# A change to a kernel

A Trainium2 kernel in raw Bass. Each change is traced through the code before it is run; then its result is given, and at the end why.

## The inputs

The reference program's inputs, by name, type and shape:

~~~text
L0_attn_x: float32 [4, 512, 256]
L0_attn_Wx: float32 [512, 256]
L0_attn_Wz: float32 [512, 256]
L0_attn_WB: float32 [8192, 256]
L0_attn_WC: float32 [8192, 256]
L0_attn_Wdt: float32 [64, 256]
L0_attn_Wlam: float32 [64, 256]
L0_attn_Wth: float32 [4096, 256]
L0_attn_A_log: float32 [64]
L0_attn_Bn_w: float32 [128]
L0_attn_Cn_w: float32 [128]
L0_attn_B_bias: float32 [64, 128]
L0_attn_C_bias: float32 [64, 128]
L0_attn_Wout: float32 [256, 512]
L0_ffn_Wr: float32 [64, 256]
L0_ffn_Wg: float32 [64, 256, 96]
L0_ffn_Wu: float32 [64, 256, 96]
L0_ffn_Wd: float32 [64, 96, 256]
~~~

## The kernel

This version passes the check below. Parts that the changes do not touch are left out, as marked.

~~~python
from contextlib import ExitStack
import numpy as np
import concourse.bass as bass
from concourse import mybir
F32 = mybir.dt.float32
F32R = mybir.dt.float32r
ALU = mybir.AluOpType
ACT = mybir.ActivationFunctionType
AX_X = mybir.AxisListType.X
P = 128
BATCH, SEQ, D = 4, 512, 256
SG = 2
# ... lines 13 to 20 left out
TT = SEQ // P
RT = SG * TT
NU = NT * SG
LAG = SG
NH, HP, NS = 64, 8, 128
NP = NH // 2
CL = 64
NC = SEQ // CL
DIN = NH * HP
KI = DIN // P
UN = 4
PW = 2 * HP
ROWW = 2 * SEQ + 32 * NC
BCW, THW = 4 * KD * P, KD * P
EPS_LN, EPS_NORM = 1e-5, 1e-6
MAGIC = 12582912.0
TWO_PI = 6.283185
class Signal:
    def __init__(self, every, ctx, nc, name, ahead=0, unit=1):
        self.sem, self.first, self.unit = ctx.enter_context(nc.semaphore(name)), 1 + ahead, unit
        every.append(self)
    def at(self, n):
        return n * self.unit + self.first
def split_matmul(e, dst, pairs, start, stop):
    n, c, ins = len(pairs) * 3, 0, None
    for (ah, al), (mh, ml) in pairs:
        for a, m in ((ah, mh), (al, mh), (ah, ml)):
            ins = e.matmul(dst, a, m, start=start and c == 0, stop=stop and c == n - 1,
# ... lines 49 to 51 left out
def build(nc, x_in, w_ffn, w_router, w_bc, w_th, w_x, w_z, w_dtl, w_dth, a_log, w_out, bias_in, norm_w_in,
          sel_ffn_in, ident_in, cst_in, out):
    with ExitStack() as ctx:
        signals = []
        def ev(name, ahead=0):
            return Signal(signals, ctx, nc, name, ahead)
# ... lines 58 to 61 left out
        bank = [ctx.enter_context(nc.psum_tensor(f"bank{i}", [P, SEQ], F32)) for i in range(8)]
        sb = sb_in(ctx)
# ... lines 64 to 67 left out
        std, rstd = sb("std", [P, TT]), sb("rstd", [P, TT])
        eps_ln, eps_nm, magic, half_pi = (sb(n, [P, 1]) for n in ("eps_ln", "eps_nm", "magic", "half_pi"))
# ... lines 70 to 73 left out
        CST = {}
        at_col = 0
        for n, w in (("shift_mask", SEQ), ("diag_mask", SEQ), ("last_row", 1), ("head_mask", 32 * (NC - 1)),
                     ("chunk_mask", P), ("row_sel", P), ("one_hot", P + 6)):
# ... lines 78 to 80 left out
        constant = lambda n: cst[:, CST[n][0]:CST[n][0] + CST[n][1]]
        row_sel = sb("row_sel", [P, P], F32R)
        one_hot = constant("one_hot")
        sel = sb("sel", [2 * GE, GT, P], F32R)
        with ExitStack() as ffn_ctx:
# ... lines 86 to 101 left out
            std1, rstd1 = sb("std1", [P, TT]), sb("rstd1", [P, TT])
        comb_dram = nc.dram_tensor("comb_dram", [NE, 2, SG, SEQ], F32R, kind="Internal").ap().bitcast(F32)
        attn_ctx = ctx
        sb = sb_in(attn_ctx)
        xbc = [sb(f"xbc{i}", [P, 4, SEQ]) for i in range(4)]
# ... lines 107 to 113 stand in the diff
        x1, x2 = sb("x1", [P, NH, TT, HP]), sb("x2", [P, NH, TT, HP])
# ... lines 115 to 121 stand in the diff
        dt_bc, al_bc = ([sb(f"{n}{i}", [P, SEQ]) for i in range(2)] for n in ("dt_bc", "al_bc"))
        end_bc = [sb(f"end_bc{i}", [P, 32 * NC]) for i in range(4)]
        rrow = sb("rrow", [P, 4, SEQ], F32R)
        wb_raw, th_raw = ([sb(f"{n}{i}", [P, w]) for i in range(2)] for n, w in (("wb_raw", BCW), ("th_raw", THW)))
# ... lines 126 to 131 left out
        bias = sb("bias", [P, NP, 4])
        norm_w = sb("norm_w", [P, 4])
        stdr = decay_t[0:8, :, :, :].rearrange("p k q a -> p (k q a)")
        rc_in, rc, rc_hi, rc_lo = sb("rc_in", [P, 32]), sb("rc", [P, 32]), sb("rc_hi", [P, 32], F32R), sb("rc_lo", [P, 32], F32R)
        dks = [xc[:, i, :] for i in range(2)]
        m1, m2 = sq[:, 0, :], sq[:, 1, :]
# ... lines 138 to 144 stand in the diff
        dect = rot[0][0:NH, 3, :]
        hrow = rot[1][0:NH, 0:3, :].rearrange("p a b -> p (a b)")[:, 0:ROWW]
        dtk = tmp[:, 0, :].rearrange("p (s t n) -> p s t n", s=2, t=TT)
        lamk = tmp[:, 1, :].rearrange("p (s t n) -> p s t n", s=2, t=TT)
        gam = tmp[:, 2, 0:TT * NH].rearrange("p (t n) -> p t n", t=TT)
        oml = tmp[:, 2, TT * NH:].rearrange("p (t n) -> p t n", t=TT)
        dlt = tmp[:, 3, 0:TT * NH].rearrange("p (t n) -> p t n", t=TT)
        coef = tmp[:, 3, TT * NH:].rearrange("p (t n) -> p t n", t=TT)
        silu_z = [sqt[:, 0, :], sqt[:, 1, :], sqs[:, 0, :], sqs[:, 1, :]]
        gated = rot[1]
        row_dram = nc.dram_tensor("row_dram", [NP, 2, ROWW], F32, kind="Internal").ap()
        rr_dram = [nc.dram_tensor(f"rr_dram{i}", [2, 8, SEQ], F32R, kind="Internal").ap().bitcast(F32) for i in range(2)]
# ... lines 157 to 159 left out
        e_init, e_phase = ev("e_init"), ev("e_phase")
        e_mean, e_xc, e_sq, e_var, e_std, e_rstd, e_xn, e_xh, e_xl = (
            ev(n) for n in "e_mean e_xc e_sq e_var e_std e_rstd e_xn e_xh e_xl".split())
        e_lg, e_sub, e_ex, e_chain, e_comb, e_ct, e_ch, e_cl = (
            ev(n) for n in "e_lg e_sub e_ex e_chain e_comb e_ct e_ch e_cl".split())
        e_hz = ev("e_hz")
        e_g, e_u, e_cb, e_down = ev("e_g"), ev("e_u"), ev("e_cb", 2 * GT), ev("e_down")
        e_silu, e_h1, e_h = ev("e_silu", 2), ev("e_h1", 2), ev("e_h", 2)
        e_hh, e_hl = ev("e_hh", LAG), ev("e_hl", LAG)
        e_wA, e_wP = ev("e_wA"), ev("e_wP")
        PHASES = 2 + SG
        e_xo = ev("e_xo")
# ... lines 172 to 179 left out
        e_rb = ev("e_rb")
        LN_TILES = [(xc, sq, xn, xh, xl, std, rstd, bank[2], bank[3]),
                    (xc1, sq1, xn1, xhs[1], xls[1], std1, rstd1, bank[4], bank[5])]
        def layernorm_pe(e, r, streams):
# ... lines 184 to 188 left out
            for r, x, xc, sq, xn, h, l, std, rstd, mb, vb in runs:
                e.wait_ge(e_sq.sem, e_sq.at(r + 1))
                for t in range(TT):
# ... lines 192 to 194 left out
            for r, x, xc, sq, xn, h, l, std, rstd, mb, vb in runs:
                e.wait_ge(e_rstd.sem, e_rstd.at(r + 1))
                for t in range(TT):
                    ins = e.matmul(mb[:, t * P:(t + 1) * P], rstd[:, t:t + 1].to_broadcast([P, P]), ident[:, :], start=True, stop=True)
                ins.then_inc(e_rb.sem, 1)
        def layernorm_dve(e, r, streams, between, f=None):
            runs = [(r + i, x) + LN_TILES[i] for i, x in enumerate(streams)]
            for r, x, xc, sq, xn, h, l, std, rstd, mb, vb in runs:
                e.wait_ge(e_mean.sem, e_mean.at(r + 1))
                for k in range(KD):
                    ins = e.tensor_tensor(xc[:, k, :], x(k), mb[:, :], ALU.subtract)
# ... lines 206 to 210 left out
            for r, x, xc, sq, xn, h, l, std, rstd, mb, vb in runs:
                e.wait_ge(e_rb.sem, e_rb.at(r + 1))
                for k in range(KD):
                    e.tensor_tensor(xn[:, k, 0:SEQ], xc[:, k, :], mb[:, :], ALU.mult).then_inc(e_xn.sem, 1)
            if f is None:
                return
            for s, (r, x, xc, sq, xn, h, l, std, rstd, mb, vb) in enumerate(runs):
                for k in range(KD):
                    e.wait_ge(e_xh.sem, e_xh.at(KD * (f * SG + s) + k + 1))
                    e.tensor_tensor(l[:, k, :], xn[:, k, 0:SEQ], h[:, k, :].bitcast(F32), ALU.subtract).then_inc(e_xl.sem, 1)
        def layernorm_act(e, r, streams, between, split=False):
            runs = [(r + i, x) + LN_TILES[i] for i, x in enumerate(streams)]
            for r, x, xc, sq, xn, h, l, std, rstd, mb, vb in runs:
                e.wait_ge(e_xc.sem, e_xc.at(r + 1))
                e.activation(sq[:, :, :], xc[:, :, :], ACT.Square).then_inc(e_sq.sem, 1)
            for r, x, xc, sq, xn, h, l, std, rstd, mb, vb in runs:
                e.wait_ge(e_var.sem, e_var.at(r + 1))
                e.activation(std[:, :], vb[:, 0:TT], ACT.Sqrt, bias=eps_ln[:, 0:1]).then_inc(e_std.sem, 1)
# ... lines 229 to 231 left out
            for r, x, xc, sq, xn, h, l, std, rstd, mb, vb in runs:
                for k in range(KD):
                    e.wait_ge(e_xn.sem, e_xn.at(KD * r + k + 1))
                    e.activation(h[:, k, :], xn[:, k, 0:SEQ], ACT.Copy).then_inc(e_xh.sem, 1)
        lgb, ctb = bank[0], [bank[1], bank[2]]
        def router_pe(e, s, r):
            e.wait_ge(e_xn.sem, e_xn.at(KD * (r + 1)))
            x = (xn, xn1)[s]
            for t in range(TT):
                for k in range(KD):
                    ins = e.matmul(lgb[:, (s * TT + t) * NE:(s * TT + t + 1) * NE], x[:, k, t * P:(t + 1) * P], wr_sb[:, k, :],
                                   start=k == 0, stop=k == KD - 1)
            ins.then_inc(e_lg.sem, 1)
        def comb_pe(e, f):
            e.wait_ge(e_comb.sem, e_comb.at(f + 1))
            e.nop(nofuse=True)
            for s in range(SG):
                for t in range(TT):
                    ins = e.transpose(ctb[s][0:NE, t * P:(t + 1) * P], comb[:, s * TT + t, :], ident[:, :])
            ins.then_inc(e_ct.sem, 1)
        CHAIN = 6
        def router_dve(e, f):
# ... lines 254 to 260 left out
            wide = lambda a: a[:, :].unsqueeze(2).to_broadcast([P, RT, NE])
            e.wait_ge(e_lg.sem, e_lg.at(SG * (f + 1)))
            step(e.tensor_reduce(lmax[:, :], logits, AX_X, ALU.max))
            e.tensor_tensor(lg[:, :, :], logits, wide(lmax), ALU.subtract).then_inc(e_sub.sem, 1)
# ... lines 265 to 272 left out
            step(e.scalar_tensor_tensor(wsel[:, :, :], rest[:, :, :], 0.0, ex[:, :, :], ALU.is_lt, ALU.mult))
            step(e.tensor_reduce(wsum[:, :], wsel[:, :, :], AX_X, ALU.add))
            step(e.reciprocal(wrec[:, :], wsum[:, :]))
            assert n[0] == CHAIN
            e.tensor_tensor(comb[:, :, :], wsel[:, :, :], wide(wrec), ALU.mult).then_inc(e_comb.sem, 1)
        def comb_dve(e, f):
            e.wait_ge(e_ch.sem, e_ch.at(f + 1))
            for s in range(SG):
                ins = e.tensor_tensor(comb_l[:, s, :], ctb[s][0:NE, :], comb_h[:, s, :].bitcast(F32), ALU.subtract)
# ... lines 282 to 316 left out
        def ffn_pe(e, f):
# ... lines 318 to 323 left out
            def group(g, G, it, first, last):
# ... lines 325 to 333 left out
                for i in range(GT):
                    if i == 0:
                        e.wait_ge(e_wP.sem, e_wP.at(GT * G + 2))
                    if i == 1:
                        e.wait_ge(e_wP.sem, e_wP.at(GT * G + 3))
                    start = first and g == 0 and i == 0
                    if start:
# ... lines 341 to 345 left out
                        for n in range(SG * KD):
                            e.matmul(bank[n][:, :], zero_w[:, :], xh[:, 0, :], start=True, stop=False, skip_group_check=True)
                        for s in range(SG):
                            down(2 * GT - 1, s)
                    for s in range(SG):
                        u = (G * GT + i) * SG + s
# ... lines 352 to 364 left out
        def ffn_start_act(e, f):
            e.wait_ge(a_wraw[0].sem, a_wraw[0].at(f * (NG // 2) + 1))
            for i in range(GT):
                e.activation(piece(w_hi[0], i), piece(w_raw[0], i), ACT.Copy).then_inc(e_wA.sem, 1)
        def ffn_act(e, f):
# ... lines 370 to 373 left out
            def group(g, G, it, first, last):
                for i in range(GT):
                    for s in range(SG):
                        u = (G * GT + i) * SG + s
# ... lines 378 to 386 left out
                        e.activation(h_hi[hslot(i, s)][:, :], hf[s][:, :], ACT.Copy).then_inc(e_hh.sem, 1)
                        if s or (last and g):
# ... lines 389 to 391 left out
                        if i < 2:
                            e.wait_ge(e_u.sem, e_u.at(SG * GT * G))
                        else:
                            e.wait_ge(e_down.sem, e_down.at(f * DOWNS + (it * 2 + g) * GT * SG + LAG))
                        e.activation(piece(w_hi[nx], i), piece(w_raw[nx], i), ACT.Copy).then_inc(e_wA.sem, 1)
            each_group(e, f, group)
        def ffn_pool(e, f):
            def lo(s, i):
                e.tensor_tensor(piece(w_lo[s], i), piece(w_raw[s], i), piece(w_hi[s], i).bitcast(F32), ALU.subtract).then_inc(e_wP.sem, 1)
# ... lines 401 to 403 left out
            def group(g, G, it, first, last):
                if not (last and g):
                    for i in range(GT):
                        e.wait_ge(e_wA.sem, e_wA.at(GT * (G + 1) + i + 1))
# ... lines 408 to 417 left out
        def ffn_dve(e, f):
            def group(g, G, it, first, last):
                for i in range(GT):
                    for s in range(SG):
                        u = (G * GT + i) * SG + s
                        e.wait_ge(e_silu.sem, e_silu.at(u + 1))
                        e.wait_ge(e_u.sem, e_u.at(u + 1))
                        e.tensor_tensor(h1[s][:, :], sg[s][:, :], up_bank[s][:, :], ALU.mult).then_inc(e_h1.sem, 1)
# ... lines 426 to 429 left out
                        e.tensor_tensor(hf[s][:, :], h1[s][:, :], gate_bank[s][:, :], ALU.mult).then_inc(e_h.sem, 1)
                        e.wait_ge(e_hh.sem, e_hh.at(u + 1))
                        e.tensor_tensor(h_lo[hslot(i, s)][:, :], hf[s][:, :],
                                                  h_hi[hslot(i, s)][:, :].bitcast(F32), ALU.subtract).then_inc(e_hl.sem, 1)
            each_group(e, f, group)
            e.wait_ge(e_down.sem, e_down.at((f + 1) * DOWNS))
            for s in range(SG):
                for m in range(KD):
                    ins = e.scalar_tensor_tensor(xs[:, s, m, :], acc(s, m)[:, :], 0.5, xs[:, s, m, :], ALU.mult, ALU.add)
# ... lines 439 to 442 left out
        def ffn_sp(e, f):
            def group(g, G, it, first, last):
                e.wait_ge(e_cb.sem, e_cb.at(SG * GT * (G - 1)))
# ... lines 446 to 448 left out
                if not last:
                    e.wait_ge(e_wP.sem, e_wP.at(GT * (G + 1)))
# ... lines 451 to 467 left out
        e_th, e_tu, e_cum = ev("e_th", 1), ev("e_tu"), ev("e_cum")
        e_rnd, e_nfr, e_afr, e_cs = ev("e_rnd"), ev("e_nfr"), ev("e_afr"), ev("e_cs")
        e_rB, e_rC, e_xb, e_xcc = ev("e_rB"), ev("e_rC", 2), ev("e_xb"), ev("e_xcc")
# ... lines 471 to 477 stand in the diff
        XBANK = [bank[0], bank[1]]
        SSB, YB = bank[2], bank[3]
        pair_w = lambda w, i, k: w[:, (i * KD + k) * P:(i * KD + k + 1) * P]
        xn_k = [xn[:, k, 0:SEQ] for k in range(KD)]
        y4 = lambda a: a.rearrange("p (k h d) -> p k h d", k=NC, h=2 * UN)
        xbanks = [bank[3], W[3], W[0], W[1]]
        def prep_pe(e, b, r):
# ... lines 485 to 489 left out
            for k in range(KD):
                ins = e.matmul(W[0][0:NH, :], wdth_sb[:, k, :], xn[:, k, 0:SEQ], start=k == 0, stop=k == KD - 1)
            for s in range(2):
                for t in range(TT):
                    for k in range(KD):
                        ins = e.matmul(W[1 + s][:, t * P:(t + 1) * P], xn[:, k, t * P + s:(t + 1) * P + s], wdtl_sb[:, k, :],
                                       start=k == 0, stop=k == KD - 1)
            ins.then_inc(e_p1.sem, 1)
# ... lines 498 to 508 stand in the diff
            for k in range(NC):
                ins = e.matmul(W[2][CL:P, k * CL:(k + 1) * CL], dect[:, k * CL:(k + 1) * CL], ident[0:NH, 0:NH],
                               start=True, stop=True)
            ins.then_inc(e_p5.sem, 1)
            A_pe(e, b * NP + 2, 2, b * (NP // 2) + 2)
        def prep_act(e, b):
            e.wait_ge(e_p1.sem, e_p1.at(b + 1))
            parts = ((sp_e[0:NH, 0, :], W[0][0:NH, :]), (tok(sp_e, 1), steps_of(0)), (tok(sp_e, 2), steps_of(1)))
# ... lines 517 to 524 left out
            e.activation(hm(sp_e), hm(sp_e), ACT.Exp, scale=-1.0)
            e.activation(tm(sp_e), tm(sp_e), ACT.Exp, scale=-1.0).then_inc(e_pc.sem, 1)
# ... lines 527 to 529 left out
            e.activation(neg_a[:, :], neg_a[:, :], ACT.Copy, scale=-1.0).then_inc(e_pc.sem, 1)
# ... lines 531 to 536 left out
            e.activation(alpha, dth, ACT.Exp, scale=neg_a[:, 0:1]).then_inc(e_pc.sem, 1)
# ... lines 538 to 540 left out
            src = W[2][CL:P, :].rearrange("p (k a q) -> p k q a", k=NC, a=2)
            e.activation(decay_t[CL:P, :, :, :], src, ACT.Copy).then_inc(e_p3.sem, 1)
        PREP_STEPS = 10
        e_pd, e_pu, e_p6 = ev("e_pd"), ev("e_pu"), ev("e_p6")
        sp_e, sp_u, sp_l = rot[1][:, 0:2, :], rot[1][:, 2:4, :], btr
        hm, tm = (lambda a: a[0:NH, 0, :]), (lambda a: a[:, 1, :])
        tok = lambda a, s: a[:, 1, (s - 1) * TT * NH:s * TT * NH].rearrange("p (t n) -> p t n", t=TT)
        steps_of = lambda s: W[1 + s][:, :].rearrange("p (t n) -> p t n", t=TT)[:, :, 0:NH]
        tail_of = lambda s: W[1 + s][:, :].rearrange("p (t n) -> p t n", t=TT)[:, :, NH:]
        def prep_dve(e, b):
            n = [0]
            def step(ins):
                ins.then_inc(e_pd.sem, 1)
# ... lines 554 to 560 stand in the diff
                ins = e.tensor_scalar(part(sp_u), part(sp_e), 1.0, None, ALU.add)
            ins.then_inc(e_pu.sem, 1)
            e.wait_ge(e_pu.sem, e_pu.at(b + 1))
# ... lines 564 to 569 stand in the diff
            step(ins)
            e.scalar_tensor_tensor(dth, W[0][0:NH, :], 0.0, sp_l[0:NH, 0, :], ALU.max, ALU.add).then_inc(e_p6.sem, 1)
# ... lines 572 to 577 stand in the diff
            step(e.tensor_tensor(alpha, alpha, alpha0, ALU.subtract))
            step(e.tensor_tensor_scan(dect, alpha0, alpha, 0.0, ALU.mult, ALU.add))
            e.tensor_copy(hrow[:, 0:SEQ], dth)
            e.tensor_copy(hrow[:, SEQ:2 * SEQ], alpha0)
            end_rows = hrow[:, 2 * SEQ:ROWW].rearrange("p (c k) -> p c k", k=NC)
# ... lines 583 to 588 stand in the diff
            step(e.tensor_tensor(coef, gam, dlt, ALU.add))
            assert n[0] == PREP_STEPS
            wide = lambda a, t: a[:, t, :].unsqueeze(2).to_broadcast([P, NH, HP])
            for t in range(TT):
                e.wait_ge(e_p2.sem, e_p2.at(TT * b + t + 1))
                src = xbanks[t][:, :].rearrange("p (n d) -> p n d", n=NH)
# ... lines 595 to 600 stand in the diff
                e.dma_start(th_raw[s][:, :], w_th[s]).then_inc(a_th[s].sem, 16)
                e.dma_start(wb_raw[s][:, :], w_bc[s]).then_inc(a_wb[s].sem, 16)
            for dst, src in ((wx_sb, w_x), (wdtl_sb, w_dtl), (wdth_sb, w_dth),
                             (bias, bias_in), (norm_w, norm_w_in), (neg_a, a_log)):
                e.dma_start(dst[:], src).then_inc(a_aw.sem, 16)
        def early_sp(e, b):
            for i in range(2):
                e.wait_ge(e_pj.sem, e_pj.at(4 * (b * NP + 1 + i)))
                e.nop(nofuse=True)
                e.dma_start(wb_raw[i][:, :], w_bc[2 + i]).then_inc(a_wb[i].sem, 16)
        def prep_sp(e, b):
            e.wait_ge(e_p4.sem, e_p4.at(b + 1))
            e.nop(nofuse=True)
            for a in range(2):
# ... lines 615 to 617 left out
                for kp in range(2):
                    dst = row_dram[:, kp, SEQ + a * (SEQ // 2):SEQ + (a + 1) * (SEQ // 2)]
                    s4 = hrow[r, SEQ:2 * SEQ].rearrange("p (t k c) -> p t k c", t=TT, k=2)
                    e.dma_start(dst.rearrange("q (t c) -> q t c", t=TT), s4[:, :, kp, :]).then_inc(a_roww.sem, 16)
# ... lines 622 to 627 left out
        def row_sp(e, dst, q, cols, sem):
            for a in range(2):
                src = row_dram[q] if isinstance(q, int) else row_dram[bass.ds(q, 1)].rearrange("a r w -> (a r) w")
                half = slice(CL * a, CL * a + CL)
                e.dma_start(dst[half, :], src[a:a + 1, cols].to_broadcast([CL, cols.stop - cols.start])).then_inc(sem, 16)
        def dt_sp(e, q, j):
            row_sp(e, dt_bc[j % 2], q, slice(0, SEQ), a_dt[j % 2].sem)
        def al_sp(e, q, j):
            row_sp(e, al_bc[j % 2], q, slice(SEQ, 2 * SEQ), a_al[j % 2].sem)
        def end_sp(e, q, j):
            row_sp(e, end_bc[j % 4], q, slice(2 * SEQ, ROWW), a_end[j % 4].sem)
# ... lines 639 to 663 stand in the diff
            e.activation(afr[:, :], nfr[:, :], ACT.Abs).then_inc(e_afr.sem, 1)
            e.activation(cs_sn[j % 2][:, 1, :], nfr[:, :], ACT.Sin, scale=-TWO_PI)
            e.wait_ge(e_afr.sem, e_afr.at(m + 1))
            e.activation(cs_sn[j % 2][:, 0, :], afr[:, :], ACT.Sin, scale=-TWO_PI, bias=half_pi[:, 0:1]).then_inc(e_cs.sem, 1)
        def A_pe(e, m, j, cnt, parts=range(4)):
# ... lines 669 to 675 stand in the diff
        def ss_pe(e, m, j):
            if j % 2 == 0:
                e.wait_ge(e_sr.sem, e_sr.at(m // 2 if isinstance(m, int) else m >> 1))
            for ty in range(2):
                e.wait_ge(e_sqs.sem, e_sqs.at(2 * m + ty + 1))
                c = (j % 2) * 2 + ty
                e.matmul(SSB[:, :], one_hot[:, 6 - 2 * c:6 - 2 * c + P], sqs[:, ty, :],
                         start=c == 0, stop=c == 3, skip_group_check=True).then_inc(e_ssm.sem, 1)
        def A_act(e, m, j, parts=range(4)):
            if parts[0] == 0:
                e.wait_ge(e_t.sem, e_t.at(2 * (m - 3)))
            for i in parts:
# ... lines 688 to 700 stand in the diff
            e.activation(stdr, SSB[0:8, :], ACT.Sqrt, scale=1.0 / NS, bias=eps_nm[0:8, 0:1]).then_inc(e_sr.sem, 1)
        def R_dve(e, gm):
# ... lines 703 to 713 stand in the diff
            e.wait_ge(e_rl.sem, e_rl.at(gm))
            e.nop(nofuse=True)
            e.dma_start(rc_in[:, :], stdr.rearrange("r (c w) -> r c w", w=32)).then_inc(a_r1.sem, 16)
            e.wait_ge(e_rl.sem, e_rl.at(gm + 1))
            e.nop(nofuse=True)
            for hl, src in ((0, rc_hi), (1, rc_lo)):
                dst = rr_dram[par][hl].rearrange("r (c w) -> (r c) w", w=32)
                e.dma_start(dst, src[:, :].bitcast(F32)).then_inc(a_r2.sem, 16)
            e.wait_ge(a_r2.sem, a_r2.at(2 * (gm + 1)))
            e.nop(nofuse=True)
            e.wait_ge(e_rC.sem, e_rC.at(2 * (gm - 1)))
# ... lines 725 to 728 left out
        def F_pe(e, n, j, cnt):
# ... lines 730 to 734 left out
            for ty, evt in ((0, e_rB), (1, e_rC)):
                e.matmul(W[ty][:, :], row_sel[r, :], rrow[r, (j % 2) * 2 + ty, :], start=True, stop=True).then_inc(evt.sem, 1)
        def F_dve1(e, n, j):
            e.wait_ge(e_X.sem, e_X.at(4 * (n + 1)))
            for ty, src, dst in ((0, e_rB, e_xb), (1, e_rC, e_xcc)):
                e.wait_ge(src.sem, src.at(n + 1))
                both = xbc[j][:, 2 * ty:2 * ty + 2, :]
                e.tensor_tensor(both, both, W[ty][:, :].unsqueeze(1).to_broadcast([P, 2, SEQ]), ALU.mult).then_inc(dst.sem, 1)
        def F_dve2(e, n, j, cnt):
# ... lines 744 to 746 left out
            e.tensor_tensor_scan(dk, constant("shift_mask"), al_bc[j % 2][:, :], 0.0, ALU.add, ALU.mult).then_inc(e_D.sem, 1)
# ... lines 748 to 750 left out
            dend = dk.rearrange("p (c w) -> p c w", w=CL)[:, :, CL - 1:CL].to_broadcast([P, 2 * TT, PW])
            e.scalar_tensor_tensor(xwp[p2][:, :].rearrange("p (c w) -> p c w", w=PW), dend, constant("last_row"),
                                             x1p[j][:, :].rearrange("p (c w) -> p c w", w=PW), ALU.add, ALU.mult).then_inc(e_xw.sem, 1)
        def F_dve3(e, n, j, q, types):
            if types[0] == 0:
# ... lines 756 to 760 left out
            for ty in types:
                bias_of = lambda i: bias[:, bass.ds(q, 1) if not isinstance(q, int) else slice(q, q + 1), i:i + 1].rearrange("p a c -> p (a c)")
                for o, i in ((R, 2 * ty), (tmp, 2 * ty + 1)):
                    ins = e.scalar_tensor_tensor(o[:, 2 * ty:2 * ty + 2, :], X[:, i, :].unsqueeze(1).to_broadcast([P, 2, SEQ]),
                                                 bias_of(i), cs_sn[j % 2][:, :, :], ALU.add, ALU.mult)
                ins.then_inc(e_t.sem, 1)
        def F_pool(e, n, j, types):
            R = rot[j % 2]
            for ty in types:
                e.wait_ge(e_t.sem, e_t.at(2 * n + ty + 1))
                e.tensor_tensor(R[:, 2 * ty, :], R[:, 2 * ty, :], tmp[:, 2 * ty + 1, :], ALU.subtract)
# ... lines 772 to 784 stand in the diff
            e.wait_ge(e_R.sem, e_R.at(p + 1))
            e.wait_ge(e_H.sem, e_H.at(p))
            e.nop(nofuse=True)
            for a in range(2):
                if a and with_F:
                    e.wait_ge(e_xb.sem, e_xb.at(p + 2))
                    e.nop(nofuse=True)
                dst, h = W[3 if a == 0 else 0], slice(CL * a, CL * a + CL)
                for k in range(NC):
                    o = dst[CL * (k % 2):CL * (k % 2) + CL, CL * (k // 2):CL * (k // 2) + CL]
                    for eo in range(2):
                        ins = e.matmul(o, R[h, eo, CL * k:CL * k + CL], R[h, 2 + eo, CL * k:CL * k + CL],
                                       start=eo == 0, stop=eo == 1)
            ins.then_inc(e_G.sem, 1)
            for eo in range(2):
# ... lines 800 to 806 stand in the diff
                ins.then_inc(e_bte.sem, 1)
        def K_act(e, p, j):
            for eo in range(2):
                e.wait_ge(e_bte.sem, e_bte.at(2 * p + eo + 1))
                e.wait_ge(e_S.sem, e_S.at(p))
                e.activation(btr[:, eo, :], W[1 + eo][:, :], ACT.Copy).then_inc(e_bt.sem, 1)
        def K_dve1(e, p, j):
# ... lines 814 to 817 left out
            for a in range(2):
                g, c = W[3 if a == 0 else 0][:, half], slice(a * SEQ // 2, (a + 1) * SEQ // 2)
                e.tensor_tensor(m1[:, c], g, dk[:, c], ALU.mult)
                ins = e.tensor_tensor(m2[:, c], g, constant("diag_mask")[:, c], ALU.mult)
            ins.then_inc(e_M.sem, 1)
        def K2_pe(e, p, j):
# ... lines 824 to 826 left out
            xw = xwp[j % 2][:, :].rearrange("p (a t w) -> p a t w", a=2, t=TT)
            S = W[3]
            for eo in range(2):
                for t in range(TT):
                    nk = 2 if t < TT - 1 else 1
                    o = S[:, eo * 128:(eo + 1) * 128].rearrange("p (a d k) -> p a k d", a=2, d=HP)[:, :, 2 * t + 1:2 * t + 1 + nk, :]
                    i = xw[:, :, t, :].rearrange("p a (k d) -> p a k d", k=2)[:, :, 0:nk, :]
                    ins = e.matmul(o, btr[:, eo, t * P:(t + 1) * P], i, start=True, stop=True)
            ins.then_inc(e_S.sem, 1)
        def K_dve2(e, p, j, cnt):
# ... lines 837 to 847 stand in the diff
            y = YB[:, :].rearrange("p (k w) -> p k w", k=NC)
            c4 = lambda a: a.rearrange("p (c k d) -> p c k d", k=2, d=HP)
            for a in range(2):
                for t in range(TT):
                    o = y[0:CL, 2 * t:2 * t + 2, PW * j + HP * a:PW * j + HP * a + HP]
                    for n, (m, x) in enumerate(((m1, x1p), (m2, x2p))):
                        e.matmul(o, m[:, (a * TT + t) * CL:(a * TT + t + 1) * CL], c4(x[j][:, :])[:, a * TT + t],
                                 start=n == 0, stop=n == 1)
        def Y2_pe(e, p, j):
            R, y, hist = rot[j % 2], YB[:, :].rearrange("p (k w) -> p k w", k=NC), st[:, :].rearrange("p (o w k) -> p o w k", o=2, k=NC)
            c16 = slice(PW * j, PW * j + PW)
            e.wait_ge(e_H.sem, e_H.at(p + 1))
            for k in range(NC):
# ... lines 861 to 863 left out
        def Y_dve(e, p, q4, n, nfr_done):
# ... lines 865 to 869 left out
            dec = dec.rearrange("p k q a -> p k (q a)").unsqueeze(3).to_broadcast([CL, NC, 2 * UN, HP])
            e.wait_ge(e_nfr.sem, e_nfr.at(nfr_done))
            e.tensor_tensor(y4(ytmp), y4(YB[CL:P, :]), dec, ALU.mult).then_inc(e_ym.sem, 1)
            e.wait_ge(e_ym.sem, e_ym.at(n + 1))
            for h in range(2):
                of = lambda a: a.rearrange("p (t h w) -> p t h w", t=TT, h=2)[:, :, h, :]
                ins = e.tensor_tensor(ysb[h * CL:(h + 1) * CL, :, cols], of(ytmp), of(YB[0:CL, :]), ALU.add)
            ins.then_inc(e_yev.sem, 1)
        e_ym = ev("e_ym")
        def in_turn(j, first, last):
            T = not (last and j == UN - 1)
            A = not last or j == 0
            SS = not last or j <= 1
            RG = j % 2 == 1 and not (last and j == 3)
            K = not (first and j == 0)
            return T, A, SS, RG, K
        def turn_pe(e, b, it, first, last):
            N, Q, NB = b * NP + it * UN, it * UN, NP // UN
            for j in range(UN):
                n, q, p, jp = N + j, Q + j, N + j - 1, (j - 1) % UN
                T, A, SS, RG, K = in_turn(j, first, last)
                ac = b * (NP // 2) + it * 2 + (j + 3) // 2 + 1
                Y = not (first and j < 2)
                if T:
# ... lines 894 to 896 left out
                if A:
# ... lines 898 to 901 left out
                if A:
                    A_pe(e, n + 3, j + 3, ac, [1])
                if SS:
                    ss_pe(e, n + 2, j)
                if last and j >= 2:
                    z_pe(e, b, j - 2)
                if K:
                    K1_pe(e, p, jp, True, T)
                if A:
# ... lines 911 to 913 left out
                if A:
                    A_pe(e, n + 3, j + 3, ac, [3])
        def turn_act(e, b, it, first, last):
            N, Q, NB = b * NP + it * UN, it * UN, NP // UN
            for j in range(UN):
                n, q, p, jp = N + j, Q + j, N + j - 1, (j - 1) % UN
                T, A, SS, RG, K = in_turn(j, first, last)
                gm = b * (NP // 2) + it * 2 + j // 2
# ... lines 922 to 927 stand in the diff
                if A:
                    A_act(e, n + 3, j + 3, [1])
                if K:
# ... lines 931 to 936 stand in the diff
                    A_act(e, n + 3, j + 3, [2, 3])
        def turn_pool(e, b, it, first, last):
            N, Q, NB = b * NP + it * UN, it * UN, NP // UN
            for j in range(UN):
# ... lines 941 to 953 stand in the diff
            for j in range(UN):
                n, q, p, jp = N + j, Q + j, N + j - 1, (j - 1) % UN
                T, A, SS, RG, K = in_turn(j, first, last)
# ... lines 957 to 962 stand in the diff
                    T_dve2(e, n + 1, j + 1)
                if j == 1 and not first:
                    Y_dve(e, n - 2, q - 1 - UN, b * NB + it - 1, n + 1 + T)
# ... lines 966 to 971 stand in the diff
                    F_dve3(e, n, j, q, [0])
                if RG:
                    R_dve(e, gm + 1)
                if K:
                    if last and j >= 2:
                        F_dve3(e, n, j, q, [1])
                    K_dve2(e, p, jp, b * NB + it + (j > 0))
                if not (last and j >= 2):
                    F_dve3(e, n, j, q, [1])
        def turn_sp(e, b, it, first, last):
            N, Q, NB = b * NP + it * UN, it * UN, NP // UN
            for j in range(UN):
                n, q, p, jp = N + j, Q + j, N + j - 1, (j - 1) % UN
                T, A, SS, RG, K = in_turn(j, first, last)
                gm = b * (NP // 2) + it * 2 + j // 2
                if not (last and j >= 2):
                    e.wait_ge(e_tu.sem, e_tu.at(n + 1))
                    e.nop(nofuse=True)
                    dt_sp(e, q + 2, j + 2)
                    e.wait_ge(e_H.sem, e_H.at(n - 1))
                    e.nop(nofuse=True)
                    end_sp(e, q + 2, j + 2)
                if not (last and j >= 1):
# ... lines 995 to 998 left out
                if not last:
                    e.wait_ge(e_pj.sem, e_pj.at(4 * (n + 3)))
# ... lines 1001 to 1003 left out
                if not (last and j >= 2):
# ... lines 1005 to 1007 left out
                if RG:
                    R_sp(e, gm + 1, (j // 2 + 1) % 2, b * NB + it + 1)
        def pairs_pe(e, b):
            N, NB, G = b * NP, NP // UN, b * (NP // 2)
# ... lines 1012 to 1018 stand in the diff
            turn_pe(e, b, NB - 1, False, True)
            p, j = N + NP - 1, UN - 1
            z_pe(e, b, 2)
# ... lines 1022 to 1025 left out
            z_pe(e, b, 3)
            Y1_pe(e, p, j, 0)
            Y2_pe(e, p, j)
        def pairs_act(e, b):
# ... lines 1030 to 1035 stand in the diff
            with e.Fori(1, NB - 1) as it:
                turn_act(e, b, it, False, False)
            turn_act(e, b, NB - 1, False, True)
            p, j = N + NP - 1, UN - 1
            K_act(e, p, j)
            z_act(e, b, 2)
# ... lines 1042 to 1058 stand in the diff
            turn_dve(e, b, 0, True, False)
            with e.Fori(1, NB - 1) as it:
                turn_dve(e, b, it, False, False)
            turn_dve(e, b, NB - 1, False, True)
            p, j = N + NP - 1, UN - 1
            K_dve1(e, p, j)
            K_dve2(e, p, j, (b + 1) * NB)
            Y_dve(e, p, NP - UN, b * NB + NB - 1, N + NP)
        def pairs_sp(e, b):
            N, NB, G = b * NP, NP // UN, b * (NP // 2)
            R_sp(e, G, 0, b * NB + 1)
            e.wait_ge(e_th.sem, e_th.at(N + 1))
# ... lines 1071 to 1076 left out
            e.wait_ge(e_t.sem, e_t.at(2 * (N + NP - 3)))
# ... lines 1078 to 1080 left out
        def z_pe(e, b, f):
# ... lines 1082 to 1084 left out
            for k in range(KD):
                ins = e.matmul(XBANK[f % 2][:, :], wz_sb[:, k, f * P:(f + 1) * P], xn[:, k, 0:SEQ], start=k == 0, stop=k == KD - 1)
            ins.then_inc(e_z.sem, 1)
        def z_act(e, b, f):
            e.wait_ge(e_ssm.sem, e_ssm.at(2 * (b + 1) * NP))
            e.wait_ge(e_z.sem, e_z.at(KI * b + f + 1))
            e.activation(silu_z[f], XBANK[f % 2][:, :], ACT.Silu).then_inc(e_sz.sem, 1)
        def tail_pe(e, b):
            e.wait_ge(e_sz.sem, e_sz.at(KI * (b + 1)))
            e.wait_ge(e_yev.sem, e_yev.at((b + 1) * (NP // UN)))
            for f in range(KI):
                for t in range(TT):
                    ins = e.transpose(bank[f][:, t * P:(t + 1) * P], ysb[:, t, f * P:(f + 1) * P], ident[:, :])
                ins.then_inc(e_yT.sem, 1)
            e.wait_ge(e_gt.sem, e_gt.at(KI * (b + 1)))
            for m in range(KD):
                for f in range(KI):
                    ins = e.matmul(bank[4 + m][:, :], wo_sb[:, f, m * P:(m + 1) * P], gated[:, f, :], start=f == 0, stop=f == KI - 1)
                ins.then_inc(e_o.sem, 1)
        def tail_dve(e, b, s):
            e.wait_ge(e_Y.sem, e_Y.at((b + 1) * NP))
            for f in range(KI):
                e.wait_ge(e_sz.sem, e_sz.at(KI * b + f + 1))
                e.wait_ge(e_yT.sem, e_yT.at(KI * b + f + 1))
                e.tensor_tensor(gated[:, f, :], silu_z[f], bank[f][:, :], ALU.mult).then_inc(e_gt.sem, 1)
            for m in range(KD):
                e.wait_ge(e_o.sem, e_o.at(KD * b + m + 1))
                e.tensor_tensor(stream(s)(m), stream(s)(m), bank[4 + m][:, :], ALU.add)
# ... lines 1113 to 1141 left out
        def _(e):
            start_signals(e, 1)
            e.wait_ge(a_const.sem, a_const.at(NCONST))
            e.activation(sel[:, :, :], sel_raw[:, :, :], ACT.Copy)
            e.activation(row_sel[:, :], constant("row_sel"), ACT.Copy).then_inc(e_init.sem, 1)
# ... lines 1147 to 1163 left out
        def _(e):
# ... lines 1165 to 1169 left out
            e.memset(magic[:, :], MAGIC)
            e.memset(half_pi[:, :], float(np.pi / 2))
# ... lines 1172 to 1235 left out
def arrays_of(a):
# ... lines 1237 to 1243 left out
        groups.append(np.concatenate([g, u, d], axis=1))
# ... lines 1245 to 1250 left out
    bias = np.concatenate([per_row(a["L0_attn_B_bias"]), per_row(a["L0_attn_C_bias"])], axis=2)
# ... lines 1252 to 1262 left out
    last = (p % CL == CL - 1).astype(np.float32)[:, None]
# ... lines 1264 to 1299 left out
~~~

## The check

Each version is built for the chip and then run in the instruction-level simulator with its race detector on. The run must end, and the outputs must be finite and agree with the reference within bounds. A version can fail by a data race, a semaphore race, a deadlock, NaN or inf, wrong values, a read of memory that it has not written, or a refusal by the build. The simulator fills memory that was never written with NaN and refuses most reads of bytes that still belong to an earlier tile. The race detector takes semaphore waits and drains, with what follows from them, as order. Queue order serves between TensorE's matmuls and transposes, except in the row-tile case below; on another engine it does not order a compute instruction's write after an earlier compute instruction's read, whatever the distance. It also counts as data races, when nothing orders them, two engines on one PSUM bank and 32-partition quadrant, reads included; two matmuls from different row tiles of one tiling mode into one bank and quadrant; and two Pool instructions in which different Q7 cores both read or both write the same 16 partitions, the cores being counted from each operand's start partition. A wait on an engine's compute instruction covers its earlier compute instructions. Most reads of SBUF or PSUM bytes last written under another tensor's name are refused, padding included.

## Change 1, to the kernel above

~~~diff
--- before.py
+++ after.py
@@ -107,7 +107,7 @@
         rot = [sb(f"rot{i}", [P, 4, SEQ]) for i in range(2)]
         tmp = sb("tmp", [P, 4, SEQ])
         cs_sn = [sb(f"cs_sn{i}", [P, 2, SEQ]) for i in range(2)]
-        ths, turns, nfr = (sb(n, [P, SEQ]) for n in ("ths", "turns", "nfr"))
+        ths, nfr = (sb(n, [P, SEQ]) for n in ("ths", "nfr"))
         sqt = sb("sqt", [P, 2, SEQ])
         sqs = sb("sqs", [P, 2, SEQ])
         btr = sb("btr", [P, 2, SEQ])
@@ -115,7 +115,7 @@
         x1p = [sb(f"x1p{i}", [P, P]) for i in range(4)]
         x2p = [sb(f"x2p{i}", [P, P]) for i in range(4)]
         xwp = [sb(f"xwp{i}", [P, P]) for i in range(2)]
-        st_in = sb("st_in", [P, 32 * NC])
+        st_in = bank[7][:, 256:512]
         st = sb("st", [P, 32 * NC])
         ysb = sb("ysb", [P, TT, DIN])
         decay_t = sb("decay_t", [P, NC, NP, 2])
@@ -138,7 +138,7 @@
         one, cum = sb("one", [P, 1]), sb("cum", [P, SEQ])
         ones = one[:, :].to_broadcast([P, SEQ])
         ytmp = cum[0:CL, :]
-        afr, rnd = ths, turns
+        afr = ths
         dth = rot[0][0:NH, 0, :]
         alpha = rot[0][0:NH, 1, :]
         alpha0 = rot[0][0:NH, 2, :]
@@ -471,7 +471,7 @@
         e_t, e_R, e_D, e_xw, e_xp = ev("e_t", 6), ev("e_R"), ev("e_D"), ev("e_xw"), ev("e_xp")
         e_G, e_M, e_bte, e_bt = ev("e_G"), ev("e_M", 1), ev("e_bte"), ev("e_bt", 4)
         e_S, e_sm, e_H, e_Y, e_yev = ev("e_S", 1), ev("e_sm"), ev("e_H", 2), ev("e_Y", 3), ev("e_yev")
-        e_pj, e_X, e_sqs, e_ssm, e_sr = ev("e_pj", 4), ev("e_X", 2), ev("e_sqs"), ev("e_ssm", 2), ev("e_sr")
+        e_pj, e_X, e_sqs, e_ssm, e_sr = ev("e_pj", 4), ev("e_X", 2), ev("e_sqs", 2), ev("e_ssm", 2), ev("e_sr")
         e_rl, e_p1, e_p2, e_p3, e_p4, e_p5, e_pc = (ev(n) for n in "e_rl e_p1 e_p2 e_p3 e_p4 e_p5 e_pc".split())
         e_z, e_sz, e_yT, e_gt, e_o = (ev(n) for n in "e_z e_sz e_yT e_gt e_o".split())
         W = [bank[4], bank[5], bank[6], bank[7]]
@@ -498,11 +498,11 @@
             A_pe(e, b * NP, 0, b * (NP // 2) + 1)
             inner(0)
             inner(1)
+            ss_pe(e, b * NP, 0)
             A_pe(e, b * NP + 1, 1, b * (NP // 2) + 1)
             e.wait_ge(e_pd.sem, e_pd.at(b * PREP_STEPS + 3))
             inner(2)
             inner(3)
-            ss_pe(e, b * NP, 0)
             ss_pe(e, b * NP + 1, 1)
             e.wait_ge(e_p4.sem, e_p4.at(b + 1))
             e.nop(nofuse=True)
@@ -554,7 +554,6 @@
                 n[0] += 1
                 e.wait_ge(e_pd.sem, e_pd.at(b * PREP_STEPS + n[0]))
             starts = lambda a: a.rearrange("p (k c) -> p k c", k=NC)[:, :, 0:1]
-            e.memset(st_in[:, :], 0.0)
             e.memset(one[:, :], 1.0)
             e.wait_ge(e_pc.sem, e_pc.at(6 * b + 2))
             for part in (hm, tm):
@@ -564,6 +563,7 @@
             for part in (hm, tm):
                 ins = e.scalar_tensor_tensor(part(sp_e), part(sp_u), 1.0, part(sp_e), ALU.subtract, ALU.subtract)
             step(ins)
+            A_dve(e, b * NP, [0])
             e.wait_ge(e_pc.sem, e_pc.at(6 * b + 5))
             for part in (hm, tm):
                 ins = e.tensor_tensor(part(sp_l), part(sp_l), part(sp_e), ALU.subtract)
@@ -572,6 +572,7 @@
             for s in range(2):
                 ins = e.scalar_tensor_tensor(dtk[:, s], steps_of(s), 0.0, tok(sp_l, s + 1), ALU.max, ALU.add)
             step(ins)
+            A_dve(e, b * NP, [1])
             e.wait_ge(e_pc.sem, e_pc.at(6 * b + 6))
             step(e.tensor_copy(alpha0, alpha))
             step(e.memset(starts(alpha0), 0.0))
@@ -583,6 +584,8 @@
             e.memset(end_rows[:, :, 0:1], 0.0)
             ends = dect.rearrange("p (k c) -> p k c", k=NC)[:, 0:NC - 1, CL - 1]
             e.tensor_copy(end_rows[:, :, 1:NC], ends.unsqueeze(1).to_broadcast([NH, 32, NC - 1])).then_inc(e_p4.sem, 1)
+            A_dve(e, b * NP + 1, [0])
+            A_dve(e, b * NP + 1, [1])
             e.tensor_tensor(gam, lamk[:, 0], dtk[:, 0], ALU.mult)
             step(e.tensor_scalar(oml, lamk[:, 1], -1.0, 1.0, ALU.mult, ALU.add))
             step(e.tensor_tensor(dlt, oml, dtk[:, 1], ALU.mult))
@@ -595,6 +598,8 @@
                 e.tensor_tensor(x1[:, :, t, :], src, wide(coef, t), ALU.mult)
                 ins = e.tensor_tensor(x2[:, :, t, :], src, wide(gam, t), ALU.mult)
             ins.then_inc(e_x12.sem, 1)
+            e.wait_ge(e_x12.sem, e_x12.at(b + 1))
+            e.memset(st_in, 0.0)
         e_x12 = ev("e_x12")
         def attn_load_sp(e, b):
             for s in range(2):
@@ -639,25 +644,26 @@
         def T_pe(e, m, j, cnt):
             e.wait_ge(a_th[j % 2].sem, a_th[j % 2].at(cnt))
             e.wait_ge(e_bt.sem, e_bt.at(2 * (m - 2)))
+            e.wait_ge(e_nfr.sem, e_nfr.at(m))
             for k in range(KD):
                 ins = e.matmul(W[2][:, :], pair_w(th_raw[j % 2], 0, k), xn_k[k], start=k == 0, stop=k == KD - 1)
             ins.then_inc(e_th.sem, 1)
         def T_dve1(e, m, j, cnt):
             e.wait_ge(e_th.sem, e_th.at(m + 1))
             e.wait_ge(a_dt[j % 2].sem, a_dt[j % 2].at(2 * cnt))
+            e.scalar_tensor_tensor(W[2][:, :], W[2][:, :], float(1 / (2 * np.pi)), dt_bc[j % 2][:, :], ALU.mult, ALU.mult).then_inc(e_tu.sem, 1)
+            e.wait_ge(e_tu.sem, e_tu.at(m + 1))
             e.wait_ge(e_nfr.sem, e_nfr.at(m))
-            e.scalar_tensor_tensor(turns[:, :], W[2][:, :], float(1 / (2 * np.pi)), dt_bc[j % 2][:, :], ALU.mult, ALU.mult).then_inc(e_tu.sem, 1)
-            e.wait_ge(e_tu.sem, e_tu.at(m + 1))
-            e.tensor_tensor_scan(cum[:, :], ones, turns[:, :], 0.0, ALU.mult, ALU.add).then_inc(e_cum.sem, 1)
+            e.tensor_tensor_scan(cum[:, :], ones, W[2][:, :], 0.0, ALU.mult, ALU.add).then_inc(e_cum.sem, 1)
         def T_dve2(e, m, j):
             e.wait_ge(e_rnd.sem, e_rnd.at(m + 1))
             e.wait_ge(e_cs.sem, e_cs.at(m))
             e.wait_ge(e_cum.sem, e_cum.at(m + 1))
-            e.scalar_tensor_tensor(nfr[:, :], rnd[:, :], MAGIC, cum[:, :], ALU.subtract, ALU.subtract).then_inc(e_nfr.sem, 1)
+            e.scalar_tensor_tensor(nfr[:, :], W[2][:, :], MAGIC, cum[:, :], ALU.subtract, ALU.subtract).then_inc(e_nfr.sem, 1)
         def T_act2(e, m, j):
             e.wait_ge(e_cum.sem, e_cum.at(m + 1))
             e.wait_ge(e_nfr.sem, e_nfr.at(m))
-            e.activation(rnd[:, :], cum[:, :], ACT.Identity, bias=magic[:, 0:1]).then_inc(e_rnd.sem, 1)
+            e.activation(W[2][:, :], cum[:, :], ACT.Identity, bias=magic[:, 0:1]).then_inc(e_rnd.sem, 1)
         def T_act3(e, m, j):
             e.wait_ge(e_nfr.sem, e_nfr.at(m + 1))
             e.wait_ge(e_t.sem, e_t.at(2 * (m - 1)))
@@ -669,7 +675,10 @@
             if parts[0] == 0:
                 e.wait_ge(a_wb[j % 2].sem, a_wb[j % 2].at(cnt))
             for i in parts:
-                e.wait_ge(e_X.sem, e_X.at(4 * m + i - 1))
+                if i % 2 == 0:
+                    e.wait_ge(e_X.sem, e_X.at(4 * m + i - 1))
+                else:
+                    e.wait_ge(e_sqs.sem, e_sqs.at(2 * m + i // 2))
                 for k in range(KD):
                     ins = e.matmul(XBANK[i % 2][:, :], pair_w(wb_raw[j % 2], i, k), xn_k[k], start=k == 0, stop=k == KD - 1)
                 ins.then_inc(e_pj.sem, 1)
@@ -688,13 +697,15 @@
                 e.wait_ge(e_pj.sem, e_pj.at(4 * m + i + 1))
                 e.activation(xbc[j % 4][:, i, :], XBANK[i % 2][:, :], ACT.Copy, scale=norm_w[:, i:i + 1])
                 if i % 2 == 0:
-                    e.wait_ge(e_sqs.sem, e_sqs.at(2 * m + i // 2))
-                e.activation(sqt[:, i % 2, :], XBANK[i % 2][:, :], ACT.Square).then_inc(e_X.sem, 1)
-        def A_pool(e, m, types=range(2)):
+                    e.wait_ge(e_sqs.sem, e_sqs.at(2 * (m - 1) + i // 2 + 1))
+                    e.activation(sqt[:, i // 2, :], XBANK[0][:, :], ACT.Square).then_inc(e_X.sem, 1)
+                else:
+                    e.activation(XBANK[1][:, :], XBANK[1][:, :], ACT.Square).then_inc(e_X.sem, 1)
+        def A_dve(e, m, types):
             for ty in types:
                 e.wait_ge(e_X.sem, e_X.at(4 * m + 2 * ty + 2))
                 e.wait_ge(e_ssm.sem, e_ssm.at(2 * (m - 1) + ty + 1))
-                e.tensor_tensor(sqs[:, ty, :], sqt[:, 0, :], sqt[:, 1, :], ALU.add).then_inc(e_sqs.sem, 1)
+                e.tensor_tensor(sqs[:, ty, :], XBANK[1][:, :], sqt[:, ty, :], ALU.add).then_inc(e_sqs.sem, 1)
         def R_act(e, gm):
             e.wait_ge(e_ssm.sem, e_ssm.at(4 * (gm + 1)))
             e.wait_ge(a_r1.sem, a_r1.at(gm))
@@ -703,11 +714,13 @@
             e.wait_ge(a_r1.sem, a_r1.at(gm + 1))
             e.wait_ge(a_r2.sem, a_r2.at(2 * gm))
             e.reciprocal(rc[:, :], rc_in[:, :]).then_inc(e_rc.sem, 1)
-            e.wait_ge(e_rc.sem, e_rc.at(2 * gm + 1))
-            e.tensor_copy(rc_hi[:, :], rc[:, :]).then_inc(e_rc.sem, 1)
-            e.wait_ge(e_rc.sem, e_rc.at(2 * gm + 2))
+        def R_act2(e, gm):
+            e.wait_ge(e_rc.sem, e_rc.at(gm + 1))
+            e.activation(rc_hi[:, :], rc[:, :], ACT.Copy).then_inc(e_rh.sem, 1)
+        def R_pool(e, gm):
+            e.wait_ge(e_rh.sem, e_rh.at(gm + 1))
             e.tensor_tensor(rc_lo[:, :], rc[:, :], rc_hi[:, :].bitcast(F32), ALU.subtract).then_inc(e_rl.sem, 1)
-        e_rc = ev("e_rc")
+        e_rc, e_rh = ev("e_rc"), ev("e_rh")
         def R_sp(e, gm, par, cnt):
             e.wait_ge(e_sr.sem, e_sr.at(gm + 1))
             e.nop(nofuse=True)
@@ -772,13 +785,14 @@
                 ins = e.tensor_tensor(R[:, 2 * ty + 1, :], R[:, 2 * ty + 1, :], tmp[:, 2 * ty, :], ALU.add)
             if ty == 1:
                 ins.then_inc(e_R.sem, 1)
-        def XP_pool(e, n, j, q):
+        def XP_act(e, n, j, q):
             e.wait_ge(e_Y.sem, e_Y.at(n - 3))
-            mask = constant("chunk_mask").rearrange("p (c k d) -> p c k d", c=2 * TT, k=2)
             for dst, src in ((x1p, x1), (x2p, x2)):
                 v = src[:, bass.ds(2 * q, 2) if not isinstance(q, int) else slice(2 * q, 2 * q + 2), :, :]
-                v = v.rearrange("p a t d -> p (a t) d").unsqueeze(2).to_broadcast([P, 2 * TT, 2, HP])
-                ins = e.tensor_tensor(dst[j % 4][:, :].rearrange("p (c k d) -> p c k d", c=2 * TT, k=2), v, mask, ALU.mult)
+                for k in range(2):
+                    o = dst[j % 4][:, :].rearrange("p (c k d) -> p c k d", c=2 * TT, k=2)[:, :, k, :]
+                    in_chunk = constant("chunk_mask")[:, k * HP:k * HP + 1]
+                    ins = e.activation(o, v.rearrange("p a t d -> p (a t) d"), ACT.Copy, scale=in_chunk)
             ins.then_inc(e_xp.sem, 1)
         def K1_pe(e, p, j, with_F, with_T):
             R = rot[j % 2]
@@ -800,7 +814,7 @@
                 if with_F and eo == 0:
                     e.wait_ge(e_xcc.sem, e_xcc.at(p + 2))
                 if eo == 1:
-                    e.wait_ge(e_tu.sem, e_tu.at(p + 1 + with_F + with_T))
+                    e.wait_ge(e_nfr.sem, e_nfr.at(p + 1 + with_F + with_T))
                     e.nop(nofuse=True)
                 for t in range(TT):
                     ins = e.transpose(W[1 + eo][:, t * P:(t + 1) * P], R[:, eo, t * P:(t + 1) * P], ident[:, :])
@@ -837,11 +851,11 @@
             e.wait_ge(e_S.sem, e_S.at(p + 1))
             e.wait_ge(e_Y.sem, e_Y.at(p))
             v = lambda a: a.rearrange("p (c k) -> p c k", k=NC)[:, :, 1:NC]
-            e.tensor_tensor(v(st_in[:, :]), v(W[3][:, 0:256]),
+            e.tensor_tensor(v(st_in), v(W[3][:, 0:256]),
                                       constant("head_mask").rearrange("p (c k) -> p c k", k=NC - 1), ALU.mult).then_inc(e_sm.sem, 1)
             e.wait_ge(e_sm.sem, e_sm.at(p + 1))
             e.wait_ge(a_end[j % 4].sem, a_end[j % 4].at(2 * cnt))
-            e.tensor_tensor_scan(st[:, :], end_bc[j % 4][:, :], st_in[:, :], 0.0, ALU.mult, ALU.add).then_inc(e_H.sem, 1)
+            e.tensor_tensor_scan(st[:, :], end_bc[j % 4][:, :], st_in, 0.0, ALU.mult, ALU.add).then_inc(e_H.sem, 1)
         def Y1_pe(e, p, j, yev):
             if j == 0:
                 e.wait_ge(e_yev.sem, e_yev.at(yev))
@@ -922,6 +936,7 @@
                 if A:
                     A_act(e, n + 3, j + 3, [0])
                 if T:
+                    XP_act(e, n + 1, j + 1, q + 1)
                     T_act2(e, n + 1, j + 1)
                 if RG:
                     R_act(e, gm + 1)
@@ -931,6 +946,8 @@
                     K_act(e, p, jp)
                 if T:
                     T_act3(e, n + 1, j + 1)
+                if RG:
+                    R_act2(e, gm + 1)
                 if last and j >= 2:
                     z_act(e, b, j - 2)
                 if A:
@@ -941,13 +958,9 @@
                 n, q, p, jp = N + j, Q + j, N + j - 1, (j - 1) % UN
                 T, A, SS, RG, K = in_turn(j, first, last)
                 gm = b * (NP // 2) + it * 2 + j // 2
-                if A:
-                    A_pool(e, n + 3, [0])
-                if T:
-                    XP_pool(e, n + 1, j + 1, q + 1)
                 F_pool(e, n, j, [0])
-                if A:
-                    A_pool(e, n + 3, [1])
+                if RG:
+                    R_pool(e, gm + 1)
                 F_pool(e, n, j, [1])
         def turn_dve(e, b, it, first, last):
             N, Q, NB = b * NP + it * UN, it * UN, NP // UN
@@ -957,6 +970,8 @@
                 gm = b * (NP // 2) + it * 2 + j // 2
                 if T:
                     T_dve1(e, n + 1, j + 1, b * (NP // 2) + it * 2 + (j + 1) // 2 + 1)
+                if not (last and j >= 2):
+                    A_dve(e, n + 2, [1])
                 F_dve1(e, n, j)
                 F_dve2(e, n, j, b * (NP // 2) + it * 2 + j // 2 + 1)
                 if T:
@@ -966,6 +981,8 @@
                 early = last and j >= 1
                 if early:
                     F_dve3(e, n, j, q, [0])
+                if A:
+                    A_dve(e, n + 3, [0])
                 if K:
                     K_dve1(e, p, jp)
                 if not early:
@@ -1012,7 +1029,6 @@
             e.wait_ge(e_p3.sem, e_p3.at(2 * b + 2))
             e.wait_ge(e_x12.sem, e_x12.at(b + 1))
             T_pe(e, N, 0, G + 1)
-            e.wait_ge(e_tu.sem, e_tu.at(N + 1))
             turn_pe(e, b, 0, True, False)
             with e.Fori(1, NB - 1) as it:
                 turn_pe(e, b, it, False, False)
@@ -1030,6 +1046,9 @@
             N, NB, G = b * NP, NP // UN, b * (NP // 2)
             R_act(e, G)
             A_act(e, N + 2, 2)
+            R_act2(e, G)
+            e.wait_ge(e_x12.sem, e_x12.at(b + 1))
+            XP_act(e, N, 0, 0)
             T_act2(e, N, 0)
             T_act3(e, N, 0)
             turn_act(e, b, 0, True, False)
@@ -1042,17 +1061,14 @@
             z_act(e, b, 3)
         def pairs_pool(e, b):
             N, NB, G = b * NP, NP // UN, b * (NP // 2)
-            A_pool(e, N)
-            A_pool(e, N + 1)
-            e.wait_ge(e_x12.sem, e_x12.at(b + 1))
-            XP_pool(e, N, 0, 0)
-            A_pool(e, N + 2)
+            R_pool(e, G)
             turn_pool(e, b, 0, True, False)
             with e.Fori(1, NB - 1) as it:
                 turn_pool(e, b, it, False, False)
             turn_pool(e, b, NB - 1, False, True)
         def pairs_dve(e, b):
             N, NB, G = b * NP, NP // UN, b * (NP // 2)
+            A_dve(e, N + 2, [0])
             R_dve(e, G)
             T_dve1(e, N, 0, G + 1)
             T_dve2(e, N, 0)
~~~

### Trace

1. Hunks in order.
- `turns` is dropped, and `rnd` becomes bank 6 (`W[2]`).
- `st_in` moves to `bank[7][:, 256:512]`, zeroed after `e_x12` instead of at the start of `prep_dve`.
- `e_sqs` gains ahead 2.
- The first `ss_pe` moves before `A_pe(b * NP + 1)`.
- `A_pool` becomes `A_dve`, called from `prep_dve`, `pairs_dve` and `turn_dve`.
- T: `T_pe` gains an `e_nfr` wait. `T_dve1`, `T_act2` and `T_dve2` work in `W[2]`.
- `A_pe` waits on `e_sqs` for odd i. `A_act` squares odd i in place in `XBANK[1]` (bank 1).
- R: the rounding copy moves to ACT (`R_act2`, `e_rh`) and the subtract to Pool (`R_pool`).
- `XP_pool` becomes `XP_act`.
- `K1_pe` waits on `e_nfr` instead of `e_tu`. `pairs_pe` loses its `e_tu` wait.

2. `at(n)` is n + 1 + ahead, so `at(n)` reads as "n increments beyond the start value". For m = 0, `e_sqs.at(2 * (m - 1) + i // 2 + 1)` gives at(-1) and at(0). With ahead 2, at(-1) is 2, below a start value of 3. The lines that start the signals are left out.

3. `st_in` in bank 7: 256 fp32 columns fit 256:512. G uses columns up to 64*3+64 = 256, and S uses 0:256, so there is no byte overlap. Can PE write bank 7 while DVE scans it? `K1_pe` waits `e_H.at(p)`, which the scan of pair p-1 increments. K2's S is followed by `e_S.at(p + 1)` before DVE touches the bank. For the first pair, `K1_pe` waits `e_R.at(p + 1)`, which comes through `e_t` from DVE instructions behind the memset. A wait on an engine's compute instruction covers its earlier compute instructions, so the memset is ordered. The multiply has one PSUM input and an SBUF mask; the scan has one PSUM input. The Trainium skill's PSUM page allows VectorE one PSUM tensor input, so both are legal. The `e_sm` wait orders the zeroed columns before the scan's read.

4. T in bank 6, m = n + 1. `T_pe` waits `e_bt.at(2 * (m - 2))` and `e_nfr.at(m)`, so the copy of the previous transpose and the last read of rnd are over. DVE then writes bank 6 in place after `e_th`, and waits `e_tu.at(m + 1)` before the scan. ACT writes bank 6 after `e_cum.at(m + 1)`, and DVE reads it after `e_rnd.at(m + 1)`. `K1_pe` overwrites it with eo = 1 after `e_nfr.at(p + 1 + with_F + with_T)`. With p = n-1 this is n+2 when T holds, which includes m = n+1, and n+1 otherwise. The removed `e_tu.at(N + 1)` in `pairs_pe` guarded the first result in bank 6; `e_nfr.at(N + 1)` in `T_pe(N + 1)` now does so.

5. `cum` is rewritten by the scan. `ytmp` shares it, and `Y_dve` reads it at j = 1. The following scan comes after `e_tu.at(m + 1)`, on a DVE instruction behind `Y_dve`, so that read is covered. ACT's read of `cum` is covered by `e_nfr.at(m)`, since `T_dve2` waited for `e_rnd`.

6. The A chain across engines. Even i, bank 0: `e_X.at(4 * m + i - 1)` covers index i-2. Odd i, bank 1: i = 1 waits `e_sqs.at(2m)`, which is type 1 of m-1; i = 3 waits at(2m+1), which is type 0 of m. Both stand behind DVE's read of bank 1. `sqt[:, i // 2]` is rewritten after at(2m-1) or at(2m), behind its reader. `sqs` is rewritten after `e_ssm.at(2 * (m - 1) + ty + 1)`, behind the matmul that reads it.

7. The A chain inside ACT. For i = 1 the printed order is:
`e.wait_ge(e_pj.sem, e_pj.at(4 * m + i + 1))`
`e.activation(xbc[j % 4][:, i, :], XBANK[i % 2][:, :], ACT.Copy, scale=norm_w[:, i:i + 1])`
`e.activation(XBANK[1][:, :], XBANK[1][:, :], ACT.Square).then_inc(e_X.sem, 1)`
The first activation reads all of bank 1, and the second writes all of it. Is there a wait between them? The `e_sqs` wait stands only in the `i % 2 == 0` branch, and the copy has no increment that a wait could name. The only wait is `e_pj`, before the copy. By the check's rule, queue order on an engine other than TensorE does not order a write after an earlier read. The pair is therefore unordered for i = 1 and i = 3 of every m, from `A_act(0)` on. Formerly both activations only read the bank and wrote SBUF, so no such pair existed.

8. Could a wait elsewhere close it? Any order has to lie between these two adjacent instructions, and the printed body is complete there. The second activation's own element-by-element in-place use is no concern.

9. Does something stop the run earlier? `A_pe(N)` at i = 3 waits for `A_dve(N, [0])`, which DVE issues after its first `step`. The moved `ss_pe` needs `A_dve(N, [1])`, which DVE issues after `e_pc.at(6 * b + 5)` and the `dtk` step. The place of `A_act` within `prep_act` is left out, so a cycle is neither shown nor excluded. Later, `A_pe(N + 2)` at i = 3 needs `A_dve(N + 2, [0])`, first in `pairs_dve`; DVE gets there, because the `inner` calls come earlier on PE.

10. Turns: `A_dve(n + 2, [1])` runs in turn n, behind `T_dve1`, for all but the last two turns, and `A_dve(n + 3, [0])` runs where A holds. In the last iteration A holds at j = 0, and its type 1 follows at j = 1, so the counts match. `XP_act` waits `e_Y.at(n - 3)`, met by Y work of the preceding turn. It uses a `[P, 1]` scale per k, legal on ScalarE.

11. R: reciprocal, then `e_rc.at(gm + 1)`, then the ACT copy, then `e_rh.at(gm + 1)`, then the Pool subtract, then `e_rl`. Operands are all SBUF. One increment per gm on each fits the counts. SBUF use only falls.

12. Weighing: the write of bank 1 by the in-place Square behind the copy's read on ACT is unordered on every schedule and is met in the first `A_act`. A cycle in the hidden part of `prep_act` is only possible. The forecast is a data race on bank 1.

Verdict before the run: it fails with a data race (chance of passing: 7 in 100).

### Result

The version passed the check. It also gave the right result on a Trainium2 chip.

## Why change 1 passed

A near version failed with a data race:

~~~text
PsumBankConflict: PSUM bank conflict (core 0): PE WRITE(bank6) and the earlier DVE READ(bank6) both use PSUM bank 6, partitions 0-31, and nothing orders them: the earlier instruction is DVE instruction #383 and engine PE is only synchronized with DVE instructions through #382.
[cut]
~~~

From that version to this one:

~~~diff
--- before.py
+++ after.py
@@ -645,4 +645,5 @@
             e.wait_ge(a_th[j % 2].sem, a_th[j % 2].at(cnt))
             e.wait_ge(e_bt.sem, e_bt.at(2 * (m - 2)))
+            e.wait_ge(e_nfr.sem, e_nfr.at(m))
             for k in range(KD):
                 ins = e.matmul(W[2][:, :], pair_w(th_raw[j % 2], 0, k), xn_k[k], start=k == 0, stop=k == KD - 1)
@@ -1029,5 +1030,4 @@
             e.wait_ge(e_x12.sem, e_x12.at(b + 1))
             T_pe(e, N, 0, G + 1)
-            e.wait_ge(e_tu.sem, e_tu.at(N + 1))
             turn_pe(e, b, 0, True, False)
             with e.Fori(1, NB - 1) as it:
~~~

The easiest place to break is bank 6, which now holds the matmul result, the scaled turns and the rounded value: `W[2]` is written by PE, then DVE, then ACT, and read last by `T_dve2`. The next `T_pe` must stay behind that read. The line that holds it is `e.wait_ge(e_nfr.sem, e_nfr.at(m))` in `T_pe`. For m = N + 1 it waits for the `nfr` of pair N; `T_dve2` had itself waited `e_rnd`, so ACT's write of bank 6 is behind it too.

The near version had only `e.wait_ge(e_tu.sem, e_tu.at(N + 1))` in `pairs_pe`. That names the DVE instruction that scales in place. The scan that reads `W[2]` comes next on DVE. The message fits: PE is synchronized through DVE #382 and collides with the read of #383, likely the scaling and the scan of pair N. Before the change the scan read `turns` in SBUF, so `e_tu` released the bank.

Pairs from N + 3 on were already held: the preceding turn's `K1_pe` waits `e_nfr.at(p + 1 + with_F + with_T)`. The first turn runs no `K1_pe`. Pair N + 2 was held by that turn's `A_pe(e, n + 3, j + 3, ac, [3])`, whose `e_sqs` wait names a DVE instruction behind `T_dve2`. For pair N + 1 only the new line serves. The deciding rule, in the check's text, is that two engines on one PSUM bank and quadrant need an order, reads included; the Trainium skill's PSUM page says the same of the chip.

The trace in hindsight. Step 7 went wrong. It took the Copy that reads `XBANK[i % 2][:, :]` and the following `e.activation(XBANK[1][:, :], XBANK[1][:, :], ACT.Square)` as a certain race. The pair is there and no wait stands between the two, but the run passed with it, on the chip too. The step read the check's sentence about a write after an earlier read as refusing every such pair. It did not ask whether an in-place instruction on the same engine, over the same elements at the same positions, is refused. Why the detector accepts this pair is not printed; the Trainium skill's PSUM page says that ScalarE's queue is strict FIFO, which does not settle what the detector accepts. The message concerns PE against DVE and gives no support to step 7. Step 12 carried the error into the verdict.

Step 4 had found the real risk and closed it with the right line. Step 9 left a cycle in `prep_act` open; the run ended, so there is none.

To carry over. When an intermediate moves from SBUF into the PSUM bank it was computed from, move the bank's release from the first consumer's signal to that of the last reader, and check the first loop trip, where waits in skipped blocks do not help.
